# A change to a kernel

A Trainium2 kernel in Tile for eight cores. Each change is traced through the code before it is run; then its result is given, and at the end why.

## The inputs

From the reference program:

~~~python
kernel_name = 'mk_cond_seq_d1_seqx_r2_18eb6f'
_drawn_inputs = setup_float32
def setup_float32(seed: int=0):
    np.random.seed(seed)
    _w = jnp.asarray
    def _rec_inputs():
        import jax
        import jax.numpy as jnp
        _rk = jax.random.key(0)
        x = -0.0003929 + 0.9999 * jax.random.normal(jax.random.fold_in(_rk, 1), (8, 512, 512), jnp.float32)
        _lenS = 512 - jax.random.randint(jax.random.fold_in(_rk, 7), (8,), 0, max(1, 512 // 4) + 1, jnp.int32)
        _lenS2 = 512 - jax.random.randint(jax.random.fold_in(_rk, 8), (8,), 0, max(1, 512 // 4) + 1, jnp.int32)
        cond_256 = -0.0209273 + 1.04763 * jax.random.normal(jax.random.fold_in(_rk, 11), (8, 128), jnp.float32)
        return (x, cond_256)
    x, cond_256 = _rec_inputs()
    def _L0_cond_setup():
        import jax, jax.numpy as jnp
        import numpy as np
        EPS = 1e-06
        def act_quant(x):
            scale = 127.0 / jnp.clip(jnp.max(jnp.abs(x), axis=-1, keepdims=True), 1e-05, None)
            return jnp.clip(jnp.round(x * scale), -128.0, 127.0) / scale
        def weight_quant(w):
            scale = 1.0 / jnp.clip(jnp.mean(jnp.abs(w)), 1e-05, None)
            return jnp.clip(jnp.round(w * scale), -1.0, 1.0) / scale
        key = jax.random.key(0)
        k0, k1, k2, k3, k4 = jax.random.split(key, 5)
        B, S, D, FF, C = (4, 2048, 512, 2048, 128)
        return {'x': jax.random.normal(k0, (B, S, D), jnp.float32), 'cond': jax.random.normal(k1, (B, C), jnp.float32), 'norm_w': jax.random.normal(k2, (D, C), jnp.float32) * 0.02, 'up_w': jax.random.normal(k3, (2 * FF, D), jnp.float32) * 0.02, 'down_w': jax.random.normal(k4, (D, FF), jnp.float32) * 0.02}
    _L0_cond_all = _L0_cond_setup()
    _L0_cond_in = {k: v for k, v in _L0_cond_all.items() if k in ('norm_w', 'up_w', 'down_w')}
    del _L0_cond_all
    return {'x': x, 'cond_256': cond_256, 'L0_cond_norm_w': _L0_cond_in['norm_w'], 'L0_cond_up_w': _L0_cond_in['up_w'], 'L0_cond_down_w': _L0_cond_in['down_w']}
def setup_float32(seed=0):
    import zlib
    import numpy as np
    out = dict(_drawn_inputs(seed))
    spreads = {}
    factors = {}
    for name, (base, spread) in spreads.items():
        noise = np.random.default_rng([zlib.crc32(name.encode()), seed]).standard_normal(out[name].shape)
        drawn = base * np.exp(spread * noise) if base else spread * noise
        out[name] = jnp.asarray(drawn.astype(out[name].dtype))
    for name, factor in factors.items():
        out[name] = (out[name] * factor).astype(out[name].dtype)
    return out
def setup_inputs():
    return {k: jnp.asarray(v).astype(jnp.bfloat16) for k, v in setup_float32(0).items()}
~~~

## The kernel

This version passes the check below.

~~~python
from concourse import bass, mybir
from concourse.libnrt import ArmIdentity, get_dma_mask_from_physical
from concourse.masks import make_identity
ACT = mybir.ActivationFunctionType
OP = mybir.AluOpType
AX = mybir.AxisListType
ENG = mybir.EngineType
BF16 = mybir.dt.bfloat16
FP16 = mybir.dt.float16
FP32 = mybir.dt.float32
I16 = mybir.dt.int16
ALL = ("core_a", "core_b", "hbm")
P = 128
NT = 4
KT = 4
MAGIC = 1536.0
ARMS = 512
def chip_of(arm):
    first = int(arm) - int(arm) % 8
    return [ArmIdentity(first + i, n=ARMS) for i in range(8)]
def root_of(arm):
    (root,) = [core for core in chip_of(arm) if core.logical % 8 == 0]
    return root
def engine_mask(arm, root):
    return get_dma_mask_from_physical(int(arm) % 128, int(root) % 128)
def arrivals(root):
    return sum(engine_mask(core, root).bit_count() for core in chip_of(root) if core != root)
def input_shard_spec():
    return {
        "x": (ALL, None, None),
        "cond_256": (ALL, None),
        "L0_cond_up_w": (ALL, None),
        "L0_cond_down_w": (None, ALL),
    }
def kernel(tc, ins, outs):
    nc = tc.nc
    x, cond = ins["x"], ins["cond_256"]
    nw, up, down = ins["L0_cond_norm_w"], ins["L0_cond_up_w"], ins["L0_cond_down_w"]
    out = outs[0]
    groups = [list(range(8))]
    engines = {ENG.PE, ENG.DVE, ENG.Activation, ENG.Pool, ENG.SP}
    with (
        tc.sbuf_pool(name="const", bufs=1) as cp,
        tc.sbuf_pool(name="work", bufs=3) as wp,
        tc.psum_pool(name="ps", bufs=2) as pp,
    ):
        up0a = cp.tile([P, 8, 2, 128], BF16, name="up0a")
        up0b = cp.tile([P, 8, 2, 128], BF16, name="up0b")
        upT = [None] + [cp.tile([P, 8, KT, 128], BF16, name=f"upT{i}") for i in range(1, 4)]
        dnT = [cp.tile([P, 8, 4, 256], FP16, name=f"dnT{i}") for i in range(2)]
        stat = cp.tile([P, 8], FP32, name="stat")
        pieces = [(0, 0), (1, 256), (0, 256), (1, 0), (2, 0), (2, 256), (3, 0), (3, 256)]
        parts = [[(0, 256)]] * 6 + [[(0, 128), (128, 128)], [(0, 128), (128, 64), (192, 64)]]
        yg = [cp.tile([P, 8, 256], BF16, name=f"yg{i}") for i in range(len(pieces))]
        with (
            tc.collective(
                replica_groups=groups,
                shared_outs=[t[:] for t in (up0a, up0b, *upT[1:], *dnT, stat, *yg)],
                sems=7 + len(pieces),
            ) as cc,
            tc.manual_schedule(engines=engines),
        ):
            s_up, s_up0b = cc.sems[0:4], cc.sems[4]
            s_stat, s_dn, s_y = cc.sems[5], cc.sems[6], cc.sems[7:]
            ys = [cp.tile([P, 256], BF16, name=f"y{i}") for i in range(len(pieces))]
            def bcast(dst, src, sem):
                inc = cc.remote_dma_broadcast_einops(
                    dst, src, remote_sem=sem, repeat="R p f -> S p R f"
                )
                trig = cc.last_trigger
                cc.wait_inc(sem, inc, acquire=[dst])
                return trig
            x_sb = cp.tile([P, NT, 512], BF16, name="x_sb")
            up_sb = cp.tile([P, 4, 512], BF16, name="up_sb")
            dn_sb = cp.tile([P, 4, 256], BF16, name="dn_sb")
            nw_sb = cp.tile([P, KT, 128], BF16, name="nw_sb")
            cond_sb = cp.tile([P, 128], BF16, name="cond_sb")
            upr = up[:, :].rearrange("(f p) d -> p f d", p=P)
            xr = x[0].rearrange("(g p) d -> p g d", p=P)
            nc.sync.dma_start(out=up_sb[:, 0:1], in_=upr[:, 0:1])
            nc.scalar.dma_start(out=x_sb[:, 0:1], in_=xr[:, 0:1])
            nc.sync.dma_start(out=cond_sb[:], in_=cond[0:1, :].to_broadcast([P, 128]))
            nc.scalar.dma_start(out=nw_sb[:], in_=nw[:, :].rearrange("(p k) c -> p k c", k=KT))
            nc.sync.dma_start(out=x_sb[:, 1:2], in_=xr[:, 1:2])
            nc.sync.dma_start(out=up_sb[:, 1:2], in_=upr[:, 1:2])
            nc.sync.dma_start(out=up_sb[:, 2:3], in_=upr[:, 2:3])
            warm = cp.tile([P, 512], BF16, name="warm")
            nc.vector.memset(warm[:], 0.5)
            ident = cp.tile([P, P], BF16, name="ident")
            make_identity(nc, ident[:])
            ident_h = cp.tile([P, P], FP16, name="ident_h")
            nc.vector.tensor_copy(ident_h[:], ident[:])
            ident_f = cp.tile([P, P], FP32, name="ident_f")
            nc.vector.tensor_copy(ident_f[:], ident[:])
            ones = cp.tile([P, P], FP32, name="ones")
            nc.vector.memset(ones[:], 1.0)
            def warmup(n):
                wt = pp.tile([P, 512], FP32, name="po")
                for i in range(n):
                    nc.tensor.matmul(wt[:], warm[:, 0:128], warm[:], start=True, stop=True)
            eps = cp.tile([P, 1], FP32, name="eps")
            nc.vector.memset(eps[:], 1e-6)
            pre = cp.tile([P, 1], FP32, name="pre")
            nc.scalar.activation(pre[:], eps[:], ACT.Sqrt)
            upk = up_sb[:].rearrange("p f (c k) -> p f k c", k=KT)
            mine = [cp.tile([P, KT, 128], BF16, name=f"mineU{f}") for f in range(4)]
            tps = [None] * 4
            def up_transpose(f, name="tp"):
                tps[f] = pp.tile([P, KT, 128], BF16, name=name)
                for k in range(KT):
                    nc.tensor.transpose(tps[f][:, k], upk[:, f, k], ident[:])
            def up_send(f, eng, sem, k0=0, k1=KT, dst=None):
                op = nc.scalar.copy if eng is nc.scalar else nc.vector.tensor_copy
                ev = op(mine[f][:, k0:k1], tps[f][:, k0:k1])
                dst = upT[f] if dst is None else dst
                bcast(
                    dst[:].rearrange("p r k c -> p r (k c)"),
                    mine[f][:, k0:k1].rearrange("p k c -> p (k c)"),
                    sem,
                )
                return ev
            def after(dma, ev):
                tc.add_manual_dep(
                    dma.ins, ev.ins.name,
                    mybir.DependencyInfo(mybir.DependencyClass.Sync, mybir.DependencyReason.DATA),
                    reason="leave the DMA engines to the weight broadcasts",
                )
            ss = cp.tile([P, NT], FP32, name="ss")
            rstd = cp.tile([P, NT], FP32, name="rstd")
            cs = cp.tile([P, KT], FP32, name="cs")
            hT = cp.tile([P, KT, NT, 128], BF16, name="hT")
            def ssq(g):
                sq = wp.tile([P, 512], BF16, name="sq")
                nc.scalar.activation(sq[:], x_sb[:, g], ACT.Square, accum_out=ss[:, g:g + 1])
            minus = cp.tile([P, 1], FP32, name="minus")
            nc.vector.memset(minus[:], -MAGIC)
            neg_half = cp.tile([P, 2], FP32, name="neg_half")
            nc.vector.memset(neg_half[:], -0.5)
            rms = cp.tile([P, NT], FP32, name="rms")
            xns = [None] * NT
            def rstd_act(g):
                sl = slice(g, g + 1)
                nc.scalar.activation(rms[:, sl], ss[:, sl], ACT.Sqrt, bias=eps[:], scale=1.0 / 512)
                nc.vector.reciprocal(rstd[:, sl], rms[:, sl])
            def rstd_pool(sl):
                nc.vector.tensor_scalar(rms[:, sl], ss[:, sl], 1.0 / 512, 1e-6, OP.mult, OP.add)
                nc.gpsimd.tensor_tensor(rstd[:, sl], rms[:, sl], neg_half[:], OP.pow)
            def xnorm(g):
                xns[g] = wp.tile([P, 512], BF16, name="xn")
                nc.vector.tensor_scalar(xns[g][:], x_sb[:, g], rstd[:, g:g + 1], None, OP.mult)
            def col_scale(k):
                junk = wp.tile([P, 128], FP32, name="junk")
                nc.vector.tensor_tensor_reduce(
                    out=junk[:], in0=nw_sb[:, k], in1=cond_sb[:], op0=OP.mult, op1=OP.add,
                    scale=1.0, scalar=1.0, accum_out=cs[:, k:k + 1],
                )
            xts = [None] * NT
            def x_transpose(g):
                xts[g] = pp.tile([P, KT, 128], BF16, name="tp")
                xk = xns[g][:].rearrange("p (c k) -> p k c", k=KT)
                for k in range(KT):
                    nc.tensor.transpose(xts[g][:, k], xk[:, k], ident[:])
            def x_evac(g, k0=0, k1=KT):
                nc.vector.tensor_tensor(
                    hT[:, k0:k1, g], xts[g][:, k0:k1],
                    cs[:, k0:k1].unsqueeze(2).to_broadcast([P, k1 - k0, 128]), OP.mult
                )
            def x_evac_act(g):
                for k in range(KT):
                    nc.scalar.mul(hT[:, k, g], xts[g][:, k], cs[:, k:k + 1])
            warmup(4)
            up_transpose(0)
            up_send(0, nc.vector, s_up[0], 0, 2, up0a)
            up_send(0, nc.vector, s_up0b, 2, 4, up0b)
            ssq(0)
            warmup(3)
            col_scale(0)
            col_scale(1)
            rstd_act(0)
            xnorm(0)
            col_scale(2)
            col_scale(3)
            x_transpose(0)
            x_evac(0, 0, 2)
            x_evac(0, 2, 4)
            ssq(1)
            rstd_act(1)
            xnorm(1)
            up_transpose(1)
            ev1 = up_send(1, nc.scalar, s_up[1])
            up_transpose(2, "po")
            nc.scalar.activation(pre[:], eps[:], ACT.Gelu)
            after(nc.sync.dma_start(out=up_sb[:, 3:4], in_=upr[:, 3:4]), ev1)
            asum = cp.tile([P, 1], FP32, name="asum")
            junk2 = cp.tile([P, 1024], BF16, name="junk2")
            def dn_abs():
                nc.scalar.activation(
                    junk2[:], dn_sb[:].rearrange("p f c -> p (f c)"), ACT.Abs, accum_out=asum[:]
                )
                bcast(stat[:].rearrange("p (r f) -> p r f", f=1), asum[:], s_stat)
            mean = cp.tile([P, 1], FP32, name="mean")
            dq = cp.tile([P, 1024], FP16, name="dq")
            mineB = cp.tile([P, 4, 256], FP16, name="mineB")
            mineT = cp.tile([P, 4, 256], FP16, name="mineT")
            tot1 = cp.tile([P, 1], FP32, name="tot1")
            wsc = cp.tile([P, 1], FP32, name="wsc")
            pms = []
            def dn_total():
                nc.vector.tensor_reduce(out=tot1[:], in_=stat[:], axis=AX.X, op=OP.add)
            def dn_mean():
                pms.append(pp.tile([P, 1], FP32, name="tp"))
                nc.tensor.matmul(pms[0][:], ones[:], tot1[:], start=True, stop=True)
            def dn_scale():
                nc.vector.tensor_scalar(mean[:], pms[0][:], 1.0 / (512 * 2048), 1e-5, OP.mult, OP.max)
                nc.vector.reciprocal(wsc[:], mean[:])
            def dn_quant():
                nc.vector.tensor_scalar(
                    dq[:], dn_sb[:].rearrange("p f c -> p (f c)"), wsc[:], MAGIC, OP.mult, OP.add
                )
                nc.vector.tensor_scalar(dq[:], dq[:], MAGIC + 1, MAGIC - 1, OP.min, OP.max)
            pts = []
            def dn_transpose():
                pts.append(pp.tile([P, 2, 4, 128], FP16, name="tp"))
                for f in range(2):
                    for d in range(4):
                        nc.tensor.transpose(
                            pts[0][:, f, d], dq[:, d * 256 + f * 128: d * 256 + f * 128 + 128], ident_h[:]
                        )
            def dn_send():
                B11, B12, B21, B22 = (mineB[:, i] for i in range(4))
                T1, T2, T3, T4 = (mineT[:, i] for i in range(4))
                for f in range(2):
                    nc.scalar.activation(
                        mineB[:, 2 * f:2 * f + 2].rearrange("p b c -> p (b c)"),
                        pts[0][:, f].rearrange("p k c -> p (k c)"), ACT.Identity, bias=minus[:],
                    )
                inc = cc.remote_dma_broadcast_einops(
                    dnT[0][:].rearrange("p r b c -> p r (b c)"), mineB[:].rearrange("p b c -> p (b c)"),
                    remote_sem=s_dn, repeat="R p f -> S p R f",
                )
                nc.gpsimd.tensor_tensor(T1, B12, B11, OP.subtract)
                nc.gpsimd.tensor_tensor(T2, B22, T1, OP.subtract)
                nc.gpsimd.tensor_tensor(T3, B22, B12, OP.subtract)
                nc.gpsimd.tensor_tensor(T4, B21, T2, OP.subtract)
                inc += cc.remote_dma_broadcast_einops(
                    dnT[1][:].rearrange("p r b c -> p r (b c)"), mineT[:].rearrange("p b c -> p (b c)"),
                    remote_sem=s_dn, repeat="R p f -> S p R f",
                )
                cc.wait_inc(s_dn, inc, acquire=[t[:] for t in dnT])
            hbuf = [cp.tile([P, 16, 128], BF16, name=f"h{g}") for g in range(NT)]
            qbuf = hbuf
            amax = [cp.tile([P, 512], BF16, name=f"amax{g}") for g in range(NT)]
            def wup(j, r, k):
                if j:
                    return upT[j][:, r, k]
                return up0a[:, r, k] if k < 2 else up0b[:, r, k - 2]
            def up_half(g, j, r0, t, k0=0, k1=KT):
                for r in range(4):
                    for k in range(k0, k1):
                        nc.tensor.matmul(
                            t[:, r], wup(j, r0 + r, k), hT[:, k, g],
                            start=(r == 0 and k == 0), stop=(r == 3 and k == KT - 1),
                        )
            abt = {}
            def gate(g, j, gp):
                ge = wp.tile([P, 512], FP32, name="ge")
                nc.scalar.activation(ge[:], gp[:].rearrange("p r c -> p (r c)"), ACT.Gelu)
                return ge
            def mult(g, j, ge, vp):
                hq = hbuf[g][:].rearrange("p (r f) c -> p r f c", f=4)[:, :, j]
                nc.vector.tensor_tensor(
                    hq, vp[:], ge[:].rearrange("p (r c) -> p r c", r=4), OP.mult
                )
            def absmax(g, j):
                hq = hbuf[g][:].rearrange("p (r f) c -> p r f c", f=4)[:, :, j]
                am = amax[g]
                ab = am if j == 0 else wp.tile([P, 512], BF16, name="ab")
                nc.vector.tensor_scalar(
                    ab[:].rearrange("p (r c) -> p r c", r=4).bitcast(I16),
                    hq.bitcast(I16), 0x7FFF, None, OP.bitwise_and,
                )
                if j:
                    nc.vector.tensor_tensor(am[:], am[:], ab[:], OP.max)
            def up_tiles():
                return [pp.tile([P, 4, 128], FP32, name=n) for n in ("gp", "vp")]
            def up_quad(g, j, pe=(), pre=(), post=(), act=()):
                gp, vp = up_tiles()
                up_half(g, j, 4, gp)
                for f in pe:
                    f()
                ge = gate(g, j, gp)
                for f in act:
                    f()
                up_half(g, j, 0, vp)
                for f in pre:
                    f()
                mult(g, j, ge, vp)
                for f in post:
                    f()
                absmax(g, j)
            def up_first():
                t0, t1 = up_tiles(), up_tiles()
                up_half(0, 0, 4, t0[0], 0, 2)
                up_half(0, 0, 0, t0[1], 0, 2)
                x_transpose(1)
                x_evac(1)
                up_half(0, 0, 4, t0[0], 2, 4)
                ge0 = gate(0, 0, t0[0])
                up_half(0, 0, 0, t0[1], 2, 4)
                mult(0, 0, ge0, t0[1])
                absmax(0, 0)
                ev2 = up_send(2, nc.scalar, s_up[2])
                after(nc.sync.dma_start(out=x_sb[:, 2:4], in_=xr[:, 2:4]), ev2)
                nc.sync.dma_start(out=dn_sb[:], in_=down[:, :].rearrange("(f p) d -> p f d", p=P))
                up_half(1, 0, 4, t1[0])
                ge1 = gate(1, 0, t1[0])
                up_half(1, 0, 0, t1[1])
                mult(1, 0, ge1, t1[1])
                absmax(1, 0)
            cdeq = [cp.tile([P, 1], FP32, name=f"cdeq{g}") for g in range(NT)]
            scol = [cp.tile([P, 1], FP32, name=f"scol{g}") for g in range(NT)]
            sbc = [cp.tile([P, 128], FP32, name=f"sbc{g}") for g in range(NT)]
            a1s = [cp.tile([P, 128], BF16, name=f"a1_{g}") for g in range(NT)]
            def fold(g):
                am = amax[g]
                nc.vector.tensor_tensor(am[:, 0:256], am[:, 0:256], am[:, 256:512], OP.max)
                nc.vector.tensor_tensor(a1s[g][:], am[:, 0:128], am[:, 128:256], OP.max)
            cts = [None] * NT
            def col_transpose(g):
                cts[g] = pp.tile([P, 128], BF16, name="tp")
                nc.tensor.transpose(cts[g][:], a1s[g][:], ident[:])
            def col(g):
                a2 = wp.tile([P, 1], FP32, name="a2")
                nc.vector.tensor_reduce(out=a2[:], in_=cts[g][:], axis=AX.X, op=OP.max)
                a3 = wp.tile([P, 1], FP32, name="a3")
                nc.vector.tensor_scalar(a3[:], a2[:], 1e-5, 1.0 / 127.0, OP.max, OP.mult)
                nc.vector.reciprocal(scol[g][:], a3[:])
                nc.vector.tensor_scalar(cdeq[g][:], a3[:], mean[:], None, OP.mult)
            def scale_bc(g):
                t = pp.tile([P, 128], FP32, name="tp")
                nc.tensor.transpose(t[:], scol[g][:].to_broadcast([P, 128]), ident_f[:])
                nc.scalar.copy(sbc[g][:], t[:])
            qis = [cp.tile([P, 16, 128], I16, name=f"qi{g}") for g in range(NT)]
            def quant(g, j, eng=nc.vector):
                eng.tensor_tensor(
                    qis[g][:, 4 * j:4 * j + 4], hbuf[g][:, 4 * j:4 * j + 4],
                    sbc[g][:].unsqueeze(1).to_broadcast([P, 4, 128]), OP.mult,
                )
            def conv(g, j):
                b = slice(4 * j + (g == 1), 4 * j + 4, 1 + (g == 1))
                nc.scalar.copy(qbuf[g][:, b], qis[g][:, b])
            Ss = [cp.tile([P, 8, 128], FP16, name=f"S{i}") for i in range(1, 5)]
            S = {(a, i): Ss[i - 1] for a in (0,) for i in range(1, 5)}
            def mix(a, i, eng=nc.vector):
                A11, A12 = qis[a][:, 0::2], qis[a][:, 1::2]
                A21, A22 = qis[a + 1][:, 0::2], qis[a + 1][:, 1::2]
                x0, x1, op = {
                    1: (A21, A22, OP.add),
                    2: (S[a, 1][:], A11, OP.subtract),
                    3: (A11, A21, OP.subtract),
                    4: (qbuf[a][:, 1::2], S[a, 2][:], OP.subtract),
                }[i]
                eng.tensor_tensor(S[a, i][:], x0, x1, op)
            banks = {}
            bank_of = {1: "po", 6: "po", 7: "po", 4: "po", 2: "gp", 5: "vp", 3: "vp"}
            def product(a, i, c0=0, c1=256, bank=None):
                bank = bank_of[i] if bank is None else bank
                key = a, bank, c0 if i == 2 else 0
                first = i in (1, 2, 5)
                if key not in banks:
                    banks[key] = pp.tile([P, 512], FP32, name=bank)
                left = {
                    1: qbuf[a][:, 0::2], 2: qbuf[a][:, 1::2], 4: qbuf[a + 1][:, 1::2],
                    3: S[a, 4][:], 5: S[a, 1][:], 6: S[a, 2][:], 7: S[a, 3][:],
                }[i]
                right = {
                    1: dnT[0][:, :, 0], 2: dnT[0][:, :, 2], 3: dnT[0][:, :, 3],
                    5: dnT[1][:, :, 0], 6: dnT[1][:, :, 1], 7: dnT[1][:, :, 2], 4: dnT[1][:, :, 3],
                }[i]
                for r in range(8):
                    nc.tensor.matmul(
                        banks[key][:, c0:c1], left[:, r], right[:, r, c0:c1],
                        start=(first and r == 0), stop=(r == 7), skip_group_check=(not first),
                    )
            yt = {(a, i): cp.tile([P, 256], FP32, name=f"yt{i}_{a}") for a in (0,) for i in (11, 12, 22)}
            piece_of = {(a, c): n for n, (a, c) in enumerate(pieces)}
            def combine(a, i, c0=0, c1=256, bank=None):
                b = a + 1
                ca, cb = cdeq[a][:], cdeq[b][:]
                lo, hi = slice(0, 256), slice(256, 512)
                def y(g, c):
                    return ys[piece_of[g, c]][:]
                dst, scale, add = {
                    1: (yt[a, 11][:], ca, x_sb[:, a, lo]),
                    2: (y(a, 0), ca, yt[a, 11][:]),
                    6: (yt[a, 12][:], ca, x_sb[:, a, hi]),
                    5: (yt[a, 22][:], cb, x_sb[:, b, hi]),
                    7: (y(b, 256), cb, yt[a, 22][:]),
                    3: (y(a, 256), ca, yt[a, 12][:]),
                    4: (y(b, 0), cb, x_sb[:, b, lo]),
                }[i]
                cols = slice(c0, c1)
                key = a, bank_of[i] if bank is None else bank, c0 if i == 2 else 0
                nc.vector.scalar_tensor_tensor(
                    dst[:, cols], banks[key][:, cols], scale, add[:, cols], OP.mult, OP.add
                )
            pos = {}
            def down_mm(g, ids, c0, w=256, name="po"):
                if (g, c0) not in pos:
                    pos[g, c0] = (pp.tile([P, 512], FP32, name=name), [])
                po, done = pos[g, c0]
                h, off = c0 // 256, c0 % 256
                for i in ids:
                    nc.tensor.matmul(
                        po[:, 0:w], qbuf[g][:, i], dnT[0][:, i // 2, 2 * (i % 2) + h, off:off + w],
                        start=(not done), stop=(len(done) == 15),
                    )
                    done.append(i)
            def finish(n, part=0):
                g, c0 = pieces[n]
                p0, pw = parts[n][part]
                nc.vector.scalar_tensor_tensor(
                    ys[n][:, p0:p0 + pw], pos[g, c0 + p0][0][:, 0:pw], cdeq[g][:],
                    x_sb[:, g, c0 + p0:c0 + p0 + pw], OP.mult, OP.add
                )
            def collect():
                for arm in tc.SwitchCoreId([ENG.Pool, ENG.SP], n=ARMS):
                    rank = arm.logical % 8
                    root = root_of(arm)
                    for n, (g, c0) in enumerate(pieces):
                        for p0, pw in parts[n]:
                            cols = slice(p0, p0 + pw)
                            if rank:
                                cc.remote_dma(
                                    yg[n][:, rank, cols], ys[n][:, cols], remote_sem=s_y[n],
                                    pid=root.pa.pnc, routing_id=root.pa.rid,
                                    dma_engine_mask=engine_mask(arm, root),
                                )
                        if rank == 0:
                            cc.wait_inc(s_y[n], len(parts[n]) * arrivals(root), acquire=[yg[n][:]])
                            rows = out[:, g * 128:(g + 1) * 128, c0:c0 + 256].rearrange("r p d -> p r d")
                            nc.sync.dma_start(out=rows[:, 0], in_=ys[n][:])
                            nc.sync.dma_start(out=rows[:, 1:8], in_=yg[n][:, 1:8])
            def do(f, *a):
                return lambda: f(*a)
            up_first()
            up_quad(0, 1, pe=[do(up_transpose, 3)], act=[do(up_send, 3, nc.scalar, s_up[3])])
            up_quad(1, 1)
            ssq(2)
            ssq(3)
            rstd_pool(slice(2, 4))
            up_quad(0, 2, act=[dn_abs], post=[do(xnorm, 2)])
            up_quad(1, 2, post=[dn_total])
            xnorm(3)
            up_quad(0, 3, post=[do(x_transpose, 2), do(x_evac, 2)])
            up_quad(1, 3, pe=[dn_mean], act=[dn_scale, do(fold, 0)], post=[dn_quant])
            fold(1)
            up_quad(2, 0, pe=[do(col_transpose, 0)])
            dn_transpose()
            dn_send()
            col(0)
            up_quad(2, 1)
            col_transpose(1)
            col(1)
            scale_bc(0)
            for j in range(4):
                quant(0, j, nc.gpsimd)
            up_quad(2, 2, pe=[do(x_transpose, 3)], act=[do(x_evac_act, 3)])
            scale_bc(1)
            quant(1, 0)
            quant(1, 1, nc.gpsimd)
            quant(1, 2, nc.gpsimd)
            up_quad(2, 3)
            fold(2)
            up_quad(3, 0, act=[do(conv, 0, 0)])
            up_quad(3, 1, pe=[do(col_transpose, 2)], act=[do(conv, 0, 1)], pre=[do(col, 2), do(quant, 1, 3)])
            scale_bc(2)
            for j in range(4):
                quant(2, j, nc.gpsimd)
            mix(0, 1)
            mix(0, 2)
            up_quad(3, 2, act=[do(conv, 0, 2), do(conv, 0, 3)])
            mix(0, 3)
            mix(0, 4, nc.gpsimd)
            up_quad(3, 3)
            fold(3)
            product(0, 1)
            combine(0, 1)
            product(0, 2)
            mix(0, 3)
            col_transpose(3)
            col(3)
            combine(0, 2)
            product(0, 6)
            scale_bc(3)
            for j in range(4):
                conv(1, j)
            combine(0, 6)
            quant(3, 0)
            product(0, 5)
            combine(0, 5)
            quant(3, 1)
            product(0, 7)
            combine(0, 7)
            quant(3, 2)
            product(0, 3)
            combine(0, 3)
            quant(3, 3)
            for j in range(4):
                conv(2, j)
            for j in range(4):
                conv(3, j)
            product(0, 4)
            combine(0, 4)
            for n in range(4, 8):
                g, c0 = pieces[n]
                for i, (p0, pw) in enumerate(parts[n]):
                    down_mm(g, range(16), c0 + p0, pw, ("gp", "vp")[i % 2])
                    finish(n, i)
            collect()
~~~

## The check

Each version is built for the chip and then run in the instruction-level simulator with its race detector on. The run must end, and the outputs must be finite and agree with the reference within bounds. A version can fail by a data race, a semaphore race, a deadlock, NaN or inf, wrong values, a read of memory that it has not written, or a refusal by the build. The simulator fills memory that was never written with NaN and refuses most reads of bytes that still belong to an earlier tile. Tile gives a tile its slot at its first write; tiles of one tag take their slots in the order in which the code first writes them, while other ready work may be reordered; a deadlock over slots is found when the kernel is built.

## Change 1, to the kernel above

~~~diff
--- before.py
+++ after.py
@@ -480,38 +480,37 @@
             mix(0, 1)
             mix(0, 2)
             up_quad(3, 2, act=[do(conv, 0, 2), do(conv, 0, 3)])
-            mix(0, 3)
             mix(0, 4, nc.gpsimd)
             up_quad(3, 3)
-            fold(3)
             product(0, 1)
             combine(0, 1)
+            mix(0, 3)
+            fold(3)
             product(0, 2)
-            mix(0, 3)
-            col_transpose(3)
-            col(3)
+            for j in range(4):
+                conv(1, j)
             combine(0, 2)
             product(0, 6)
+            col_transpose(3)
+            combine(0, 6)
+            col(3)
+            product(0, 5)
             scale_bc(3)
-            for j in range(4):
-                conv(1, j)
-            combine(0, 6)
+            combine(0, 5)
             quant(3, 0)
-            product(0, 5)
-            combine(0, 5)
-            quant(3, 1)
             product(0, 7)
             combine(0, 7)
-            quant(3, 2)
+            quant(3, 1)
             product(0, 3)
             combine(0, 3)
-            quant(3, 3)
+            quant(3, 2)
             for j in range(4):
                 conv(2, j)
             for j in range(4):
                 conv(3, j)
             product(0, 4)
             combine(0, 4)
+            quant(3, 3)
             for n in range(4, 8):
                 g, c0 = pieces[n]
                 for i, (p0, pw) in enumerate(parts[n]):
~~~

### Trace

1. The hunk, in order.
 - The `mix(0, 3)` after `up_quad(3, 2, …)` goes. The later one stays, now after `combine(0, 1)`. It touches `Ss[2]`, `qis[0]` and `qis[1]`.
 - `fold(3)` moves after `product(0, 1)` and `combine(0, 1)`: `amax[3]`, `a1s[3]`.
 - `conv(1, j)` moves ahead of `combine(0, 2)`: `qis[1]`, `hbuf[1]`.
 - `col_transpose(3)`, `col(3)` and `scale_bc(3)` spread out between products: tag `tp`, `scol[3]`, `cdeq[3]`, `sbc[3]`.
 - `quant(3, 0..2)` each come later, and `quant(3, 3)` moves past both `conv` loops and past `combine(0, 4)`: `qis[3]`, `hbuf[3]`, `sbc[3]`.
 - No semaphore, shape or pool changes.

2. Does dropping one `mix(0, 3)` leave `S3` without a writer? `S[0,3]` is `A11 - A21`, that is `qis[0][:,0::2] - qis[1][:,0::2]`. The only readers are `7: S[a, 3][:]` in `product(0, 7)`. `4: (qbuf[a][:, 1::2], S[a, 2][:], OP.subtract)` reads S2, not S3. The remaining `mix(0, 3)` is written before `product(0, 7)`, and `quant(1, 3)` ran in `up_quad(3, 1)`. `S3` therefore has its writer in time.

3. Does the later `fold(3)` still precede its consumer? `absmax(3, 3)` closes `up_quad(3, 3)`, then `fold(3)` writes `a1s[3]`, and `col_transpose(3)` reads it after `product(0, 6)`. Then `col(3)` reads `cts[3]` and writes `scol[3]`, and `scale_bc(3)` transposes `scol[3]` into `sbc[3]`. The first `quant(3, 0)` follows `scale_bc(3)`. This chain is in order.

4. PSUM tags. `po`: product 1 opens key (0,"po",0), and 6, 7 and 4 reuse it. `gp`: product 2. `vp`: product 5, then 3 reuses it. The order among these products is 1, 2, 6, 5, 7, 3, 4 both before and after. `tp`: `cts[3]` first, then the `scale_bc(3)` tile, each with its reader written after it. No first write of a tag changes place relative to others of its tag, and each tile's last reader is still written before the first write that needs its slot, so no slot cycle arises here.
 Product 6 accumulates on product 1 without start, and `combine(0, 1)` is written before it; product 2's `gp` does not touch that bank.

5. Does the earlier `conv(1, j)` overwrite something still needed? For g = 1, `slice(4j+1, 4j+4, 2)` gives j=0: blocks 1,3; j=1: 5,7; j=3: 13,15. It writes the odd blocks of `hbuf[1]`. Their earlier readers, `quant(1, 0..3)`, are all written before. The readers after it are `qbuf[a + 1][:, 1::2]` in `product(0, 4)`. All sixteen `qis[1]` blocks exist. Closed by `pre=[do(col, 2), do(quant, 1, 3)]`.

6. Is `qis[3]` complete when `conv(3, j)` reads it? `quant(3, j)` writes `qis[g][:, 4 * j:4 * j + 4]`; `conv` with g = 3 has `(g == 1)` = 0, so `b = slice(4j, 4j+4, 1)`.
 - j=0: reads blocks 0..3, written by `quant(3, 0)` after `combine(0, 5)`.
 - j=1: 4..7, written after `combine(0, 7)`.
 - j=2: 8..11, written after `combine(0, 3)`.
 - j=3: reads `qis[3][:, 12:16]`. The only writer of these is `quant(3, 3)`, which now stands after `combine(0, 4)`, below the whole `conv(3, j)` loop.
 `mix` uses only a = 0, so `qis[0]` and `qis[1]`; nothing else writes `qis[3]`.

7. Could the dependency tracker order `quant(3, 3)` first? Dependencies follow the order in which the code accesses the tiles. `nc.scalar.copy(qbuf[g][:, b], qis[g][:, b])` comes first, so the later vector write becomes a write after read and must wait for it. It must also wait because it reads `hbuf[3][:, 12:16]`, which that copy overwrites (`qbuf = hbuf`). The read before the write is thus enforced, not merely possible.
 `qi3` comes from `cp` under its own name with `bufs=1`, and its slot is taken at `quant(3, 0)`, so this is no missing-slot problem; the 12:16 part alone has no writer.

8. What follows? ScalarE reads int16 bytes never written and puts the converted result into `qbuf[3][:, 12:16]`. Then `down_mm(3, range(16), …)` uses blocks 12..15 in pieces 6 and 7, so rows of token group 3 would be spoiled. Since the bytes are read as int16, the fill may look like a finite integer, in which case wrong values would be the visible sign.

9. Weighing. Steps 2 to 5 find nothing. Step 6 is certain on every schedule: `conv(3, 3)` reads `qis[3][:, 12:16]` before `quant(3, 3)` writes it. The read of unwritten memory is met first, with spoiled outputs after it. The forecast is failure by an unwritten read, with finite wrong values as the alternative.

Verdict before the run: it reads memory that it has not written, or goes out of bounds (chance of passing: 2 in 100).

### Result

The version read memory that it had not written, or went out of bounds.

~~~text
concourse.bass_interp.WorkerFailure: Worker process crashed during simulation: 1 (exit code 1), 2 (exit code 1), 3 (exit code 1), 5 (exit code 1), 8 (exit code 1)
Worker 1 raised RuntimeError: Attempt to read data for sbuf tensor qi3_271 (id: 96) accessed memory that's uninitialized
(The other workers' errors are in this exception's `raised`, and on stderr.)
~~~

## Trying a fix

Step 6 found this fault. Worker 1's `qi3_271` is `qis[3]`, whose blocks 12 to 15 `conv(3, 3)` reads unwritten. A repair must write `quant(3, 3)` before that loop; just ahead of it keeps the move past `quant(3, 2)` and `conv(2, j)`.

~~~diff
--- before.py
+++ after.py
@@ -507,9 +507,9 @@
             for j in range(4):
                 conv(2, j)
+            quant(3, 3)
             for j in range(4):
                 conv(3, j)
             product(0, 4)
             combine(0, 4)
-            quant(3, 3)
             for n in range(4, 8):
                 g, c0 = pieces[n]
~~~

All sixteen blocks of `qis[3]` now have a writer before `conv(3, j)` reads them, and `quant(3, 3)` reads `hbuf[3]` before the copy overwrites it. No tile, semaphore or PSUM tag is added. On VectorE `quant(3, 3)` needs only `sbc[3]` and `hbuf[3]`, both produced earlier, so no cycle appears. A second fault hidden among the moved lines is the remaining risk; the operands of each product still precede it, so it weighs little. Chance of passing: 95 in 100.

The patched version was refused by the build.

~~~text
(TensorTensor: I-759)Source Kernel "test_kernel:timed_kernel"File "kernel.py",line 345 [ERROR] [NCC_EBIR028] Integer TensorTensor operation mult requires matching dtypes for all operands, got in0=bfloat16 in1=float32 out=int16 - All operands of an integer TensorTensor operation on Pool must have the same dtype. Shift operations are the exception where in1 (shift amount) must be uint32.
~~~

### A second try, on top of the first

The unwritten read of `qi3_271` no longer shows; a build refusal shows instead. A `mult` on Pool has in0=bfloat16, in1=float32 and out=int16, and with an integer output Pool wants one dtype throughout. Only `quant` matches: `hbuf[g]` is BF16, `sbc[g]` FP32, `qis[g]` I16, and `eng.tensor_tensor` is Pool where `nc.gpsimd` is passed. Neither change 1 nor the first patch touches those calls, so the rule was likely checked only once the simulation no longer failed, though as the check is described the build comes before the simulator. A repair can keep this mixed-dtype product off Pool at `quant(0, j)`, `quant(1, 1)`, `quant(1, 2)` and `quant(2, j)`. VectorE, the default of `quant`, already serves `quant(1, 0)` and `quant(3, j)`, and dropping the argument leaves tiles and numbers alone. `mix(0, 4)` on Pool is floating point and may stay.

~~~diff
--- before.py
+++ after.py
@@ -465,10 +465,10 @@
             scale_bc(0)
             for j in range(4):
-                quant(0, j, nc.gpsimd)
+                quant(0, j)
             up_quad(2, 2, pe=[do(x_transpose, 3)], act=[do(x_evac_act, 3)])
             scale_bc(1)
             quant(1, 0)
-            quant(1, 1, nc.gpsimd)
-            quant(1, 2, nc.gpsimd)
+            quant(1, 1)
+            quant(1, 2)
             up_quad(2, 3)
             fold(2)
@@ -477,5 +477,5 @@
             scale_bc(2)
             for j in range(4):
-                quant(2, j, nc.gpsimd)
+                quant(2, j)
             mix(0, 1)
             mix(0, 2)
~~~

No integer-output product is left on Pool, so the quoted rule has nothing to refuse. The ten calls enter the VectorE stream in written order, after the `scale_bc` whose result they read and before the `conv` and `mix` that read `qis`, so no cycle between engines or over slots arises. VectorE may still meet a build rule of its own, but the message names Pool only, and `quant(1, 0)` has the same form. Chance of passing: 86 in 100.

The patched version passed the check.

The pass confirms the order of `quant(3, 3)` and `conv(3, j)` and accepts the kernel without ten Pool multiplies; nothing ran on a chip. Both faults shown are cured, but the Pool share of `quant` is given up. The first try's "keeps the move past `quant(3, 2)`" is wrong: `quant(3, 3)` stood below `quant(3, 2)` before change 1 too, so the patch keeps only the move past the `conv(2, j)` loop. "so the rule was likely checked only once the simulation no longer failed" is a guess, and leaves unexplained that the first kernel passed with the same ten calls.

## Why change 1 failed

The case is decided by program order: a copy written before the only writer of its source reads nothing written, since the later write is ordered behind the read. This comes from the code and the first message. Before the change all four `quant(3, j)` calls stood above the `conv(3, j)` loop.

A chip would be harmed too (not run): the copy would put leftover bytes into blocks 12 to 15 of `qbuf[3]`, destroying the products there, and `down_mm(3, range(16), …)` feeds them to both output pieces of group 3.

The second rule is the build's: an integer `TensorTensor` operation on Pool takes operands of one dtype, shifts apart. It rests on the build's message alone. No printed run shows why it was applied to that version and not to the first kernel.

The trace in hindsight. The forecast was right, for the real cause. Step 6 decided it, and step 7 closed the escape that the scheduler might hoist the last `quant`; both hold. Recounted, the blocks that step 5 lists for g = 1 and the product order in step 4 hold too. Step 5's list of earlier readers of `hbuf[1]` is incomplete: `absmax(1, j)` reads it as well, also above `conv(1, j)`, so its conclusion stands. The result settles the doubt of step 8: the unwritten bytes were refused on reading, before a wrong value could show. The trace did not weigh the operand dtypes of the Pool calls, which change 1 left alone and over which the build refused the first try. The patched version takes those calls off Pool.

To carry over. When sliced producer calls are spread out between other work, match every slice, the last included, against the loop that consumes them: a single call moved past that loop leaves its slice without a writer, and dependency tracking then enforces the wrong order.
